# A change to a kernel

A Trainium2 kernel in Tile for eight cores. Each change is traced through the code before it is run; then its result is given, and at the end why.

## The inputs

From the reference program:

~~~python
kernel_name = 'mk_flamingo_gated_d1_seqx_r4_f8da83'
~~~

The reference program's inputs, by name, type and shape, before any split over the cores:

~~~text
x: bfloat16 [64, 128, 256]
ctx_1024: bfloat16 [64, 128, 256]
g_xattn: bfloat16 [1]
g_ffn: bfloat16 [1]
L0_ffn_w_router: bfloat16 [256, 16]
L0_ffn_b_router: bfloat16 [16]
L0_ffn_w1: bfloat16 [1024, 256]
L0_ffn_b1: bfloat16 [1024]
L0_ffn_w2: bfloat16 [256, 1024]
L0_ffn_b2: bfloat16 [256]
~~~

## The kernel

This version passes the check below.

~~~python
import numpy as np
from concourse import bass, mybir
from concourse.libnrt import get_dma_mask_from_physical, logical_to_physical_core_id, PhysicalAddress
BF = mybir.dt.bfloat16
F32 = mybir.dt.float32
ALU = mybir.AluOpType
AF = mybir.ActivationFunctionType
ENG = mybir.EngineType
NB, S, D, H, NH, NE = 8, 128, 256, 1024, 16, 16
NC = 8
BIG = -1.0e30
def input_shard_spec():
    sh = (("core_a", "core_b", "hbm"), None, None)
    return {"x": sh, "ctx_1024": sh}
def _consts(nc):
    import ml_dtypes
    ident = np.eye(128, dtype=np.float32)
    p = np.arange(128)
    par = np.stack([(p // 16) % 2 == 0, (p // 16) % 2 == 1], axis=1).astype(np.float32)
    ind = np.zeros((16, H), np.float32)
    for e in range(NE):
        ind[e, 64 * e:64 * (e + 1)] = 1.0
    return (
        nc.inline_tensor(ident.astype(ml_dtypes.bfloat16), "ident_c"),
        nc.inline_tensor(par, "par_c"),
        nc.inline_tensor(ind.astype(ml_dtypes.bfloat16), "ind_c"),
    )
def kernel(tc, ins, outs):
    nc = tc.nc
    out = outs[0]
    x_d, c_d = ins["x"], ins["ctx_1024"]
    ident_d, par_d, ind_d = _consts(nc)
    with (
        tc.sbuf_pool(name="const", bufs=1) as cp,
        tc.sbuf_pool(name="work", bufs=3) as wp,
        tc.sbuf_pool(name="pt", bufs=3) as ptp,
        tc.psum_pool(name="ps", bufs=2) as sp,
        tc.psum_pool(name="pm", bufs=1) as mp,
    ):
        ident = cp.tile([128, 128], BF, name="ident")
        par = cp.tile([128, 2], F32, name="par")
        ind = cp.tile([128, H], BF, name="ind")
        mks = [cp.tile([128, 128], BF, name=f"mk{i}") for i in range(3)]
        xt = [cp.tile([128, 2, D], BF, name=f"x{i}") for i in range(4)]
        vt = [cp.tile([128, 2, D + 16], BF, name=f"v{i}") for i in range(4)]
        w1n = cp.tile([128, 8, D], BF, name="w1n")
        w2n = cp.tile([128, 2, H], BF, name="w2n")
        wr = cp.tile([128, 2, NE], BF, name="wr")
        br = cp.tile([128, NE], BF, name="br")
        b2 = cp.tile([128, D], BF, name="b2")
        g = cp.tile([128, 2], BF, name="g")
        xv = x_d[:, :, :].rearrange("b s d -> s b d")
        cv = c_d[:, :, :].rearrange("b s d -> s b d")
        nc.gpsimd.memset(ind[:], 0.0)
        nc.sync.dma_start(out=xt[0][:, 0, :], in_=xv[:, 0, :])
        nc.sync.dma_start(out=ident[:], in_=ident_d[:, :])
        nc.sync.dma_start(out=vt[0][:, :, 0:D], in_=cv[:, 0:2, :])
        nc.sync.dma_start(out=par[:], in_=par_d[:, :])
        nc.sync.dma_start(out=xt[0][:, 1, :], in_=xv[:, 1, :])
        nc.sync.dma_start(out=w1n[:], in_=ins["L0_ffn_w1"][:, :].rearrange("(c p) d -> p c d", p=128))
        nc.sync.dma_start(out=xt[1][:], in_=xv[:, 2:4, :])
        nc.sync.dma_start(out=vt[1][:, :, 0:D], in_=cv[:, 2:4, :])
        nc.sync.dma_start(out=g[:, 0:1], in_=ins["g_xattn"][:].unsqueeze(0).to_broadcast([128, 1]))
        nc.sync.dma_start(out=g[:, 1:2], in_=ins["g_ffn"][:].unsqueeze(0).to_broadcast([128, 1]))
        nc.sync.dma_start(out=wr[:], in_=ins["L0_ffn_w_router"][:, :].rearrange("(c p) e -> p c e", p=128))
        nc.sync.dma_start(out=w2n[:], in_=ins["L0_ffn_w2"][:, :].rearrange("(c p) h -> p c h", p=128))
        nc.sync.dma_start(out=xt[2][:], in_=xv[:, 4:6, :])
        nc.sync.dma_start(out=br[:], in_=ins["L0_ffn_b_router"][:].unsqueeze(0).to_broadcast([128, NE]))
        nc.sync.dma_start(out=b2[:], in_=ins["L0_ffn_b2"][:].unsqueeze(0).to_broadcast([128, D]))
        nc.sync.dma_start(out=ind[1:17, :], in_=ind_d[:, :])
        nc.sync.dma_start(out=ind[0:1, :], in_=ins["L0_ffn_b1"][:].unsqueeze(0))
        nc.sync.dma_start(out=vt[2][:, :, 0:D], in_=cv[:, 4:6, :])
        nc.sync.dma_start(out=xt[3][:], in_=xv[:, 6:8, :])
        nc.sync.dma_start(out=vt[3][:, :, 0:D], in_=cv[:, 6:8, :])
        tg = cp.tile([128, 2], F32, name="tg")
        eps = cp.tile([128, 1], F32, name="eps")
        ones = cp.tile([128, 128], BF, name="ones")
        wrf = cp.tile([128, 2, NE], F32, name="wrf")
        wrh = cp.tile([128, 2, 2, NE], BF, name="wrh")
        w1T = cp.tile([128, 2, H], BF, name="w1T")
        w2T = cp.tile([128, 8, D], BF, name="w2T")
        recv = cp.tile([128, NC, NB, D], BF, name="recv")
        yo = [cp.tile([128, D], BF, name=f"yo{b}") for b in range(NB)]
        mv1 = [cp.tile([128, 2, 2], F32, name=f"mv1_{i}") for i in range(4)]
        nm1 = [cp.tile([128, 2], F32, name=f"nm1_{i}") for i in range(4)]
        rs1 = [cp.tile([128, 2], F32, name=f"rs1_{i}") for i in range(4)]
        xh = [cp.tile([128, D], BF, name=f"xh{b}") for b in range(NB)]
        bank = {"o": "a", "tx": "a", "lp": "a", "mT": "a", "hp0": "b", "tq": "b", "hp1": "c", "y": "d"}
        def mtile(name, tag=None):
            return mp.tile([128, 512], F32, name=name, tag=tag or bank[name])
        def mtile_bf(name, tag=None):
            return mp.tile([128, 1024], BF, name=name, tag=tag or bank[name])
        def X(b):
            return xt[b // 2][:, b % 2, :]
        def V(b):
            return vt[b // 2][:, b % 2, :]
        st = {}
        def ln1_stats_v(i, js=(0, 1)):
            for j in js:
                s6 = wp.tile([128, 6], F32, name="s6")
                nc.vector.bn_stats(s6[:], xt[i][:, j, :])
                nc.vector.bn_aggr(mv1[i][:, j, :], s6[:])
            w = slice(js[0], js[-1] + 1)
            nc.vector.tensor_scalar(nm1[i][:, w], mv1[i][:, w, 0], -1.0, None, ALU.mult)
        def ln1_stats_a(i, js=(0, 1)):
            w = slice(js[0], js[-1] + 1)
            nc.scalar.activation(rs1[i][:, w], mv1[i][:, w, 1], AF.Ln, bias=eps[:])
            nc.scalar.activation(rs1[i][:, w], rs1[i][:, w], AF.Exp, scale=-0.5)
        def ln1_stats(i, js=(0, 1)):
            ln1_stats_v(i, js)
            ln1_stats_a(i, js)
        def mvn(v):
            if ("mvn", v) not in st:
                st["mvn", v] = wp.tile([128, 2, 2], F32, name="mvn")
            return st["mvn", v]
        def ln1_next(b):
            s6 = wp.tile([128, 6], F32, name="s6")
            nc.vector.bn_stats(s6[:], X(b))
            yield
            mv = mvn(b - 4)
            nc.vector.bn_aggr(mv[:, 1, :], s6[:])
            yield
            nm = wp.tile([128, 1], F32, name="nmn")
            nc.vector.tensor_scalar(nm[:], mv[:, 1, 0:1], -1.0, None, ALU.mult)
            st["nm", b] = nm
            yield
        def ln1_apply(b, eng):
            i, j = b // 2, b % 2
            if b >= 4:
                eng.tensor_scalar(xh[b][:], X(b), st.pop(("nm", b))[:], st.pop(("rs", b))[:], ALU.add, ALU.mult)
                return
            eng.tensor_scalar(xh[b][:], X(b), nm1[i][:, j:j + 1], rs1[i][:, j:j + 1], ALU.add, ALU.mult)
        def T_pe(b):
            p = mtile_bf("tq")
            for c in range(2):
                nc.tensor.transpose(p[:, 128 * c:128 * c + 128], xh[b][:, 128 * c:128 * c + 128], ident[:])
            for c in range(2):
                nc.tensor.transpose(p[:, 256 + 128 * c:384 + 128 * c], V(b)[:, 128 * c:128 * c + 128], ident[:])
            st["tq", b] = p
        def T_ev(b):
            p = st.pop(("tq", b))
            kT = wp.tile([128, 2, 128], BF, name="kT")
            qT = wp.tile([128, 2, 2, 128], BF, name="qT")
            pq = p[:, 0:256].rearrange("p (c q) -> p c q", c=2)
            nc.vector.tensor_scalar(qT[:, :, 0, :], pq, par[:, 0:1], None, ALU.mult)
            yield
            nc.vector.tensor_scalar(qT[:, :, 1, :], pq, par[:, 1:2], None, ALU.mult)
            yield
            nc.vector.tensor_copy(kT[:], p[:, 256:512].rearrange("p (c q) -> p c q", c=2))
            st["qk", b] = (qT, kT)
            yield
        def S_pe(b):
            qT, kT = st.pop(("qk", b))
            ss = [sp.tile([128, 8, 128], F32, name="s") for _ in range(2)]
            for c in range(2):
                for t in range(2):
                    for g2 in range(2):
                        r = 32 * (2 * t + g2)
                        nc.tensor.matmul(
                            ss[t][:, 4 * g2 + 2 * c:4 * g2 + 2 * c + 2, :],
                            lhsT=kT[r:r + 32, c, :], rhs=qT[r:r + 32, c, :, :],
                            start=True, stop=True, tile_position=(r, 0))
            for t in range(2):
                st["s", b, t] = ss[t]
        def S_exp(b, t):
            P = ptp.tile([128, 8, 128], BF, name=f"P{t}")
            nc.scalar.activation(P[:], st.pop(("s", b, t))[:], AF.Exp, scale=0.25)
            st["P", b, t] = P
        def S_mask(b, t):
            P = st["P", b, t]
            nc.gpsimd.affine_select(out=P[:], in_=P[:], pattern=[[0, 8], [1, 128]], compare_op=ALU.is_ge,
                                    fill=0.0, base=0, channel_multiplier=-1)
        def PV_pe(b, t):
            if t == 0:
                st["o", b] = mtile("o")
            o = st["o", b]
            P = st.pop(("P", b, t))
            for i in range(8):
                g2, c, eo = (i >> 2) & 1, (i >> 1) & 1, i & 1
                h = 8 * c + 2 * (2 * t + g2) + eo
                rhs = V(b)[:, 16 * h:D + 16].rearrange("p (n d) -> p n d", d=16)[:, ::(16 - h), :]
                nc.tensor.matmul(o[:, 32 * h:32 * h + 32], lhsT=P[:, i, :], rhs=rhs, start=True, stop=True)
        def PV_ev(b):
            o = st.pop(("o", b))
            ov = o[:].rearrange("p (h n d) -> p h n d", h=16, n=2)
            a = wp.tile([128, D], BF, name="a")
            rd = wp.tile([128, 16, 1], F32, name="rd")
            nc.vector.reciprocal(rd[:], ov[:, :, 1, 0:1])
            yield
            nc.vector.scalar_tensor_tensor(a[:].rearrange("p (h d) -> p h d", h=16), ov[:, :, 0, :], tg[:, 0:1],
                                           rd[:].to_broadcast([128, 16, 16]), ALU.mult, ALU.mult)
            yield
            x1 = wp.tile([128, D], BF, name="x1")
            nc.vector.tensor_tensor(x1[:], a[:], X(b), ALU.add)
            st["x1", b] = [x1]
            yield
            s6 = wp.tile([128, 6], F32, name="s6f")
            mv = mvn(b)
            nc.vector.bn_stats(s6[:], x1[:])
            yield
            nc.vector.bn_aggr(mv[:, 0, :], s6[:])
            st["x1", b] += [mv]
            yield
            x1b = wp.tile([128, D], BF, name="x1b")
            nc.vector.tensor_tensor(x1b[:], x1[:], b2[:], ALU.add)
            st["x1b", b] = x1b
            yield
        def PV_rs(b):
            mv = st["x1", b][1]
            n = 2 if b + 4 < NB else 1
            lnv = wp.tile([128, 2], F32, name="lnv")
            rr = wp.tile([128, 2], F32, name="rr")
            r2g = wp.tile([128, 1], F32, name="r2g")
            mk = mks[b % 3]
            nc.scalar.activation(lnv[:, 0:n], mv[:, 0:n, 1], AF.Ln, bias=eps[:])
            nc.scalar.activation(rr[:, 0:n], lnv[:, 0:n], AF.Exp, scale=-0.5)
            r2 = rr[:, 0:1]
            if n == 2:
                st["rs", b + 4] = rr[:, 1:2]
            st["x1", b] += [r2, mk, r2g]
            yield
            nc.scalar.activation(mk[:, 0:1], lnv[:, 0:1], AF.Exp, scale=0.5)
            nc.scalar.activation(mk[:, 32:33], mv[:, 0, 0:1], AF.Copy)
            nc.scalar.activation(r2g[:], rr[:, 0:1], AF.Copy, scale=tg[:, 1:2])
            yield
        def X_pe(b):
            x1 = st["x1", b][0]
            p = mtile_bf("tx")
            for c in range(2):
                nc.tensor.transpose(p[:, 128 * c:128 * c + 128], x1[:, 128 * c:128 * c + 128], ident[:])
            st["tx", b] = p
        def X_ev(b):
            xT = wp.tile([128, 2, 128], BF, name="xT")
            nc.vector.tensor_copy(xT[:], st.pop(("tx", b))[:, 0:256].rearrange("p (c q) -> p c q", c=2))
            st["xT", b] = xT
        def R_pe(b):
            xT = st["xT", b]
            lp = mtile("lp")
            for c in range(2):
                for l in range(2):
                    nc.tensor.matmul(lp[:, 0:16], lhsT=xT[:, c, :], rhs=wrh[:, l, c, :], start=(c + l == 0),
                                     stop=(c + l == 2))
            st["lp", b] = lp
        def R_ev(b):
            _, _, r2, mk, _ = st["x1", b]
            lg = wp.tile([128, 16], F32, name="lg")
            nc.vector.scalar_tensor_tensor(lg[:], st.pop(("lp", b))[:, 0:16], r2, br[:], ALU.mult, ALU.add)
            yield
            m8 = wp.tile([128, 8], F32, name="m8")
            nc.vector.max(m8[:], lg[:])
            yield
            nc.vector.tensor_scalar(mk[:, 1:17], lg[:], m8[:, 3:4], BIG, ALU.is_lt, ALU.mult)
            yield
        def M_pe(b):
            p = mtile_bf("mT")
            nc.tensor.transpose(p[:, 0:128], st["x1", b][3][:], ident[:])
            st["mT", b] = p
        def M_ev(b):
            mT = wp.tile([128, 128], BF, name="mTs")
            nc.vector.tensor_copy(mT[:], st.pop(("mT", b))[:, 0:128])
            st["mTs", b] = mT
        def F1_pe(b, half):
            xT, mT = st["xT", b], st["mTs", b]
            hp = mtile(f"hp{half}")
            for jj in range(4):
                j = 4 * half + jj
                for c in range(2):
                    nc.tensor.matmul(hp[:, 128 * jj:128 * jj + 128], lhsT=w1T[:, c, 128 * j:128 * j + 128],
                                     rhs=xT[:, c, :], start=(c == 0), stop=False)
                nc.tensor.matmul(hp[:, 128 * jj:128 * jj + 128], lhsT=ind[:, 128 * j:128 * j + 128], rhs=mT[:],
                                 start=False, stop=True)
            st["hp", b, half] = hp
        def F1_ev(b, half):
            hT = wp.tile([128, 4, 128], BF, name=f"hT{half}")
            nc.scalar.activation(hT[:], st.pop(("hp", b, half))[:].rearrange("p (j q) -> p j q", j=4), AF.Relu)
            st["hT", b, half] = hT
        def F2_pe(b, half):
            if half == 0:
                st["y", b] = mtile("y")
            hT = st.pop(("hT", b, half))
            for jj in range(4):
                j = 4 * half + jj
                nc.tensor.matmul(st["y", b][:, 0:256], lhsT=hT[:, jj, :], rhs=w2T[:, j, :], start=(j == 0), stop=(j == 7))
        def F2_ev(b):
            _, _, _, _, r2g = st.pop(("x1", b))
            nc.vector.scalar_tensor_tensor(yo[b][:], st.pop(("y", b))[:, 0:256], r2g[:], st.pop(("x1b", b))[:], ALU.mult, ALU.add)
        def W1(c):
            p = mtile_bf("tw", "cd"[c])
            for j in range(8):
                nc.tensor.transpose(p[:, 128 * j:128 * j + 128], w1n[:, j, 128 * c:128 * c + 128], ident[:])
            nc.vector.tensor_copy(w1T[:, c, :], p[:])
        def W2(j2):
            p = mtile_bf("tw", "cd"[j2])
            for jj in range(4):
                j = 4 * j2 + jj
                for c in range(2):
                    nc.tensor.transpose(p[:, 256 * jj + 128 * c:256 * jj + 128 * c + 128],
                                        w2n[:, c, 128 * j:128 * j + 128], ident[:])
            nc.scalar.copy(w2T[:, 4 * j2:4 * j2 + 4, :], p[:].rearrange("p (j d) -> p j d", j=4))
        def WS():
            for k in range(2):
                p = mtile("ws", "cd"[k])
                for c in range(2):
                    nc.tensor.matmul(p[:], lhsT=ones[:], rhs=w1T[:, c, 512 * k:512 * k + 512], start=(c == 0),
                                     stop=(c == 1))
                nc.scalar.activation(ind[32:33, 512 * k:512 * k + 512], p[32:33, :], AF.Copy, scale=-256.0)
        def WR():
            p = mtile("wc", "a")
            for c in range(2):
                nc.tensor.matmul(p[:, 0:16], lhsT=ones[:], rhs=wr[:, c, :], start=(c == 0), stop=(c == 1))
            for c in range(2):
                nc.vector.tensor_tensor(wrf[:, c, :], wr[:, c, :], p[:, 0:16], ALU.subtract)
            nc.vector.tensor_copy(wrh[:, 0, :, :], wrf[:])
            nc.vector.tensor_tensor(wrh[:, 1, :, :], wrf[:], wrh[:, 0, :, :], ALU.subtract)
        def gates():
            nc.vector.tensor_scalar(tg[:], tg[:], 1.0, None, ALU.add)
            nc.vector.reciprocal(tg[:], tg[:])
            nc.vector.tensor_scalar(tg[:], tg[:], -2.0, 1.0, ALU.mult, ALU.add)
            nc.vector.tensor_scalar(b2[:], b2[:], tg[:, 1:2], None, ALU.mult)
        ovw = out[:, :, :].rearrange("(r b) s d -> s r b d", r=NC)
        phys = [logical_to_physical_core_id(n) for n in range(128)]
        def send(b):
            for arm in tc.SwitchCoreId([ENG.Pool, ENG.SP], n=128):
                r = arm.logical % 8
                root = phys[arm.logical - r]
                if r:
                    pa = PhysicalAddress.from_phys(root)
                    cc.remote_dma(recv[:, r, b, :], yo[b][:], remote_sem=cc.sems[b], pid=pa.pnc,
                                  routing_id=pa.rid, dma_engine_mask=get_dma_mask_from_physical(int(arm), root))
                else:
                    if b == 0:
                        cc.wait_entry_barrier(synchronizes=[])
                    nc.sync.dma_start(out=ovw[:, 0, b, :], in_=yo[b][:])
                    inc = sum(bin(get_dma_mask_from_physical(phys[arm.logical + q], root)).count("1")
                              for q in range(1, 8))
                    cc.wait_inc(cc.sems[b], inc, acquire=[recv[:, 1:8, b, :]])
                    nc.sync.dma_start(out=ovw[:, 1:8, b, :], in_=recv[:, 1:8, b, :])
        with tc.collective(replica_groups=[list(range(8))], shared_outs=[recv[:]], sems=NB) as cc:
            with tc.manual_schedule(engines={ENG.PE, ENG.Activation, ENG.DVE, ENG.Pool}):
                nc.vector.memset(eps[:], 1e-5)
                for m in mks:
                    nc.gpsimd.memset(m[:], 0.0)
                nc.vector.memset(ones[:], 1.0 / 256)
                nc.scalar.preload_act_table_set("natural_log_exp_and_others")
                for i in range(4):
                    nc.gpsimd.memset(vt[i][:, :, D:D + 16], 1.0)
                def go(g, n=9):
                    for _ in range(n):
                        if next(g, 1):
                            break
                ln1_stats(0, (0,))
                ln1_apply(0, nc.vector)
                ln1_stats(0, (1,))
                T_pe(0)
                go(T_ev(0))
                ln1_apply(1, nc.vector)
                S_pe(0)
                S_exp(0, 0)
                S_mask(0, 0)
                S_exp(0, 1)
                S_mask(0, 1)
                T_pe(1)
                ln1_stats_v(1)
                go(T_ev(1))
                ln1_stats_a(1)
                ln1_apply(2, nc.gpsimd)
                W1(0)
                S_pe(1)
                nc.scalar.activation(tg[:], g[:], AF.Exp, scale=2.0)
                S_exp(1, 0)
                S_mask(1, 0)
                S_exp(1, 1)
                ln1_apply(3, nc.gpsimd)
                S_mask(1, 1)
                gates()
                W1(1)
                PV_pe(0, 0)
                PV_pe(0, 1)
                pv = PV_ev(0)
                go(pv, 3)
                T_pe(2)
                te = T_ev(2)
                WR()
                W2(0)
                X_pe(0)
                go(te, 1)
                X_ev(0)
                go(te)
                S_pe(2)
                go(ln1_next(4))
                go(pv, 2)
                rs = PV_rs(0)
                go(rs, 1)
                R_pe(0)
                re = R_ev(0)
                S_exp(2, 0)
                S_mask(2, 0)
                go(re, 1)
                T_pe(3)
                te = T_ev(3)
                W2(1)
                go(rs, 1)
                S_exp(2, 1)
                go(te, 1)
                go(re, 1)
                go(te, 1)
                go(re, 1)
                go(te, 1)
                go(pv)
                WS()
                go(ln1_next(5))
                M_pe(0)
                M_ev(0)
                for v in range(1, NB + 1):
                    hv, hs, ht = v < NB, v + 2 < NB, v + 3 < NB
                    pv = te = re = rs = iter(())
                    if hv:
                        PV_pe(v, 0)
                        PV_pe(v, 1)
                        pv = PV_ev(v)
                    go(pv, 3)
                    F1_pe(v - 1, 0)
                    F1_ev(v - 1, 0)
                    if v + 3 < NB:
                        ln1_apply(v + 3, nc.gpsimd)
                    if v + 1 < NB:
                        S_mask(v + 1, 1)
                    if v >= 3:
                        send(v - 3)
                    if hs:
                        S_pe(v + 2)
                    if hv:
                        X_pe(v)
                        go(pv, 2)
                        X_ev(v)
                        rs = PV_rs(v)
                        go(rs, 1)
                    if v >= 2:
                        F2_ev(v - 2)
                    F1_pe(v - 1, 1)
                    F1_ev(v - 1, 1)
                    go(rs, 1)
                    if hv:
                        R_pe(v)
                        re = R_ev(v)
                    if hs:
                        S_exp(v + 2, 0)
                        S_mask(v + 2, 0)
                        S_exp(v + 2, 1)
                    if ht:
                        T_pe(v + 3)
                        te = T_ev(v + 3)
                    go(re, 1)
                    go(te, 1)
                    go(re, 1)
                    go(te, 1)
                    go(re, 1)
                    go(te, 1)
                    go(pv)
                    F2_pe(v - 1, 0)
                    F2_pe(v - 1, 1)
                    if hv:
                        M_pe(v)
                        M_ev(v)
                    if v + 5 < NB:
                        go(ln1_next(v + 5))
                F2_ev(NB - 1)
                send(NB - 2)
                send(NB - 1)
~~~

## The check

Each version is built for the chip and then run in the instruction-level simulator with its race detector on. The run must end, and the outputs must be finite and agree with the reference within bounds. A version can fail by a data race, a semaphore race, a deadlock, NaN or inf, wrong values, a read of memory that it has not written, or a refusal by the build. The simulator fills memory that was never written with NaN and refuses most reads of bytes that still belong to an earlier tile. Tile gives a tile its slot at its first write; tiles of one tag take their slots in the order in which the code first writes them, while other ready work may be reordered; a deadlock over slots is found when the kernel is built.

## Change 1, to the kernel above

~~~diff
--- before.py
+++ after.py
@@ -52,21 +52,22 @@
         xv = x_d[:, :, :].rearrange("b s d -> s b d")
         cv = c_d[:, :, :].rearrange("b s d -> s b d")
         nc.gpsimd.memset(ind[:], 0.0)
+        nc.scalar.preload_act_table_set("natural_log_exp_and_others")
         nc.sync.dma_start(out=xt[0][:, 0, :], in_=xv[:, 0, :])
         nc.sync.dma_start(out=ident[:], in_=ident_d[:, :])
         nc.sync.dma_start(out=vt[0][:, :, 0:D], in_=cv[:, 0:2, :])
         nc.sync.dma_start(out=par[:], in_=par_d[:, :])
         nc.sync.dma_start(out=xt[0][:, 1, :], in_=xv[:, 1, :])
+        nc.scalar.dma_start(out=wr[:], in_=ins["L0_ffn_w_router"][:, :].rearrange("(c p) e -> p c e", p=128))
         nc.sync.dma_start(out=w1n[:], in_=ins["L0_ffn_w1"][:, :].rearrange("(c p) d -> p c d", p=128))
+        nc.scalar.dma_start(out=g[:, 0:1], in_=ins["g_xattn"][:].unsqueeze(0).to_broadcast([128, 1]))
         nc.sync.dma_start(out=xt[1][:], in_=xv[:, 2:4, :])
+        nc.sync.dma_start(out=w2n[:], in_=ins["L0_ffn_w2"][:, :].rearrange("(c p) h -> p c h", p=128))
         nc.sync.dma_start(out=vt[1][:, :, 0:D], in_=cv[:, 2:4, :])
-        nc.sync.dma_start(out=g[:, 0:1], in_=ins["g_xattn"][:].unsqueeze(0).to_broadcast([128, 1]))
         nc.sync.dma_start(out=g[:, 1:2], in_=ins["g_ffn"][:].unsqueeze(0).to_broadcast([128, 1]))
-        nc.sync.dma_start(out=wr[:], in_=ins["L0_ffn_w_router"][:, :].rearrange("(c p) e -> p c e", p=128))
-        nc.sync.dma_start(out=w2n[:], in_=ins["L0_ffn_w2"][:, :].rearrange("(c p) h -> p c h", p=128))
+        nc.sync.dma_start(out=b2[:], in_=ins["L0_ffn_b2"][:].unsqueeze(0).to_broadcast([128, D]))
         nc.sync.dma_start(out=xt[2][:], in_=xv[:, 4:6, :])
         nc.sync.dma_start(out=br[:], in_=ins["L0_ffn_b_router"][:].unsqueeze(0).to_broadcast([128, NE]))
-        nc.sync.dma_start(out=b2[:], in_=ins["L0_ffn_b2"][:].unsqueeze(0).to_broadcast([128, D]))
         nc.sync.dma_start(out=ind[1:17, :], in_=ind_d[:, :])
         nc.sync.dma_start(out=ind[0:1, :], in_=ins["L0_ffn_b1"][:].unsqueeze(0))
         nc.sync.dma_start(out=vt[2][:, :, 0:D], in_=cv[:, 4:6, :])
@@ -85,7 +86,7 @@
         nm1 = [cp.tile([128, 2], F32, name=f"nm1_{i}") for i in range(4)]
         rs1 = [cp.tile([128, 2], F32, name=f"rs1_{i}") for i in range(4)]
         xh = [cp.tile([128, D], BF, name=f"xh{b}") for b in range(NB)]
-        bank = {"o": "a", "tx": "a", "lp": "a", "mT": "a", "hp0": "b", "tq": "b", "hp1": "c", "y": "d"}
+        bank = {"o": "a", "tx": "a", "lp": "a", "mT": "c", "hp0": "b", "tq": "b", "hp1": "c", "y": "d"}
         def mtile(name, tag=None):
             return mp.tile([128, 512], F32, name=name, tag=tag or bank[name])
         def mtile_bf(name, tag=None):
@@ -259,17 +260,18 @@
             mT = wp.tile([128, 128], BF, name="mTs")
             nc.vector.tensor_copy(mT[:], st.pop(("mT", b))[:, 0:128])
             st["mTs", b] = mT
-        def F1_pe(b, half):
+        def F1_pe(b, half, jjs=(0, 1, 2, 3)):
             xT, mT = st["xT", b], st["mTs", b]
-            hp = mtile(f"hp{half}")
-            for jj in range(4):
+            if jjs[0] == 0:
+                st["hp", b, half] = mtile(f"hp{half}")
+            hp = st["hp", b, half]
+            for jj in jjs:
                 j = 4 * half + jj
                 for c in range(2):
                     nc.tensor.matmul(hp[:, 128 * jj:128 * jj + 128], lhsT=w1T[:, c, 128 * j:128 * j + 128],
                                      rhs=xT[:, c, :], start=(c == 0), stop=False)
                 nc.tensor.matmul(hp[:, 128 * jj:128 * jj + 128], lhsT=ind[:, 128 * j:128 * j + 128], rhs=mT[:],
                                  start=False, stop=True)
-            st["hp", b, half] = hp
         def F1_ev(b, half):
             hT = wp.tile([128, 4, 128], BF, name=f"hT{half}")
             nc.scalar.activation(hT[:], st.pop(("hp", b, half))[:].rearrange("p (j q) -> p j q", j=4), AF.Relu)
@@ -290,16 +292,15 @@
                 nc.tensor.transpose(p[:, 128 * j:128 * j + 128], w1n[:, j, 128 * c:128 * c + 128], ident[:])
             nc.vector.tensor_copy(w1T[:, c, :], p[:])
         def W2(j2):
-            p = mtile_bf("tw", "cd"[j2])
+            p = mtile_bf("tw", "c")
             for jj in range(4):
                 j = 4 * j2 + jj
                 for c in range(2):
                     nc.tensor.transpose(p[:, 256 * jj + 128 * c:256 * jj + 128 * c + 128],
                                         w2n[:, c, 128 * j:128 * j + 128], ident[:])
             nc.scalar.copy(w2T[:, 4 * j2:4 * j2 + 4, :], p[:].rearrange("p (j d) -> p j d", j=4))
-        def WS():
-            for k in range(2):
-                p = mtile("ws", "cd"[k])
+        def WS(k):
+                p = mtile("ws", "d")
                 for c in range(2):
                     nc.tensor.matmul(p[:], lhsT=ones[:], rhs=w1T[:, c, 512 * k:512 * k + 512], start=(c == 0),
                                      stop=(c == 1))
@@ -341,7 +342,6 @@
                 for m in mks:
                     nc.gpsimd.memset(m[:], 0.0)
                 nc.vector.memset(ones[:], 1.0 / 256)
-                nc.scalar.preload_act_table_set("natural_log_exp_and_others")
                 for i in range(4):
                     nc.gpsimd.memset(vt[i][:, :, D:D + 16], 1.0)
                 def go(g, n=9):
@@ -376,17 +376,21 @@
                 W1(1)
                 PV_pe(0, 0)
                 PV_pe(0, 1)
+                WR()
                 pv = PV_ev(0)
-                go(pv, 3)
                 T_pe(2)
                 te = T_ev(2)
-                WR()
+                go(pv, 1)
+                go(te, 1)
+                go(pv, 1)
+                go(te, 1)
+                go(pv, 1)
+                go(te)
                 W2(0)
                 X_pe(0)
-                go(te, 1)
                 X_ev(0)
-                go(te)
                 S_pe(2)
+                WS(0)
                 go(ln1_next(4))
                 go(pv, 2)
                 rs = PV_rs(0)
@@ -407,7 +411,7 @@
                 go(re, 1)
                 go(te, 1)
                 go(pv)
-                WS()
+                WS(1)
                 go(ln1_next(5))
                 M_pe(0)
                 M_ev(0)
@@ -429,6 +433,7 @@
                         send(v - 3)
                     if hs:
                         S_pe(v + 2)
+                    F1_pe(v - 1, 1, (0, 1))
                     if hv:
                         X_pe(v)
                         go(pv, 2)
@@ -437,7 +442,7 @@
                         go(rs, 1)
                     if v >= 2:
                         F2_ev(v - 2)
-                    F1_pe(v - 1, 1)
+                    F1_pe(v - 1, 1, (2, 3))
                     F1_ev(v - 1, 1)
                     go(rs, 1)
                     if hv:
~~~

### Trace

1. Diff hunks in order.
 - Input loads: `preload_act_table_set` moves up before the DMAs. `wr` and `g[:, 0:1]` load from `nc.scalar`. `w2n` and `b2` load earlier on `nc.sync`. Tiles and shapes are unchanged.
 - `bank`: `mT` moves from tag "a" to tag "c" (pool `mp`, `bufs=1`).
 - `F1_pe`: takes `jjs`. The `hp` tile is made when `jjs[0] == 0` and stored in `st` at once.
 - `W2`: both halves use tag "c". `WS(k)`: one half per call, tag "d".
 - The old preload line is removed.
 - Prologue: `WR()` moves to directly after `PV_pe(0, 1)`, before `pv = PV_ev(0)`. `pv` and `te` steps are interleaved, and `WS(0)` follows `S_pe(2)`.
 - `WS()` becomes `WS(1)`.
 - Loop: `F1_pe(v - 1, 1, (0, 1))` goes before `X_pe(v)`, and `(2, 3)` stays at the old place.

2. PSUM budget. Pool `ps` has two slots of `[128, 8, 128]` F32, which is 4096 bytes, or two banks each: four banks. Pool `pm` has tags a, b, c, d at one 2 KiB bank each: four banks. The total is eight of eight. No new tag appears, since "tw" and "ws" are passed as names with an explicit tag. Space is unchanged.

3. Loads. Do the moved DMAs still write before the first read? `wr` is first read in `WR()`, `g` in the `tg` Exp, `w2n` in `W2(0)`, and `b2` in `gates()`. All of these are later in the code, and Tile generates the waits. The Trainium skill's DMA page says DMAs from SP and ACT are both HWDGE; these are plain copies without a cast or accumulate, so either issuer is legal. `g[:, 0:1]` and `g[:, 1:2]` are different columns, so two issuers do not conflict. The preload names the same table set as before. This closes.

4. `F1_pe` split. For v=1: `(0, 1)` creates `hp1`, and `j` = 4, 5 fill columns 0:256. Then `(2, 3)` gives `j` = 6, 7 and columns 256:512 of the same tile through `st["hp", b, half]`. `F1_pe(v - 1, 0)` uses the default tuple and creates `hp0`. Each 128-column group starts with `start=(c == 0)` and closes before the next group starts, so no open group loses its written-bits to another's start. What PE runs between the halves is `X_pe(v)`, on tag "a", another bank. `F1_ev` pops the tile after the second half. This closes.

5. Tag "c" sequence. Prologue: `W1(0)`, copied by DVE; `W2(0)`, copied by Activation; `W2(1)`, copied by Activation; `mT(0)`, copied by `M_ev(0)`. Each evacuation is written right after its fill. In the loop `hp1(v-1)` is evacuated by `F1_ev(v - 1, 1)`, and then `M_pe(v)` and `M_ev(v)` follow. In the next trip `hp1(v)` comes after `M_ev(v)`. The last trip, v=8, has `hv` false and no `mT`. Every occupant's last reader precedes the next occupant's first write. This closes.

6. Tag "d" sequence: `W1(1)` with its DVE copy, `WS(0)` with its activation, `WS(1)` with its activation, then `y(0)` in trip v=1. `y(0)` is read by `F2_ev(0)` in trip 2, before `F2_pe(1, 0)` there writes `y(1)`. `WS(0)` needs `w1T` for both `c`, written by `W1(0)` and `W1(1)` earlier. Its output is `ind[32:33, 0:512]`, a row not touched by the DMAs into rows 0:17 and covered earlier by the memset of `ind`. This closes.

7. Tag "a" in the prologue. Who holds it when `WR()` writes? `PV_pe(0, 0)` does `st["o", b] = mtile("o")` with `bank["o"] = "a"`, and sixteen matmuls over the two calls fill it. The next line is now `WR()`, which does `p = mtile("wc", "a")` and writes `p[:, 0:16]` by matmul. The pool has `bufs=1`, so `wc` needs the slot that `o(0)` holds.

8. When is `o(0)` released? Its readers are in `PV_ev(0)`: `nc.vector.reciprocal(rd[:], ov[:, :, 1, 0:1])` and the `scalar_tensor_tensor` reading `ov[:, :, 0, :]`. `PV_ev` is a generator, so `pv = PV_ev(0)` issues nothing. The reciprocal is issued at the first `go(pv, 1)`, and the second read at the second `go(pv, 1)`. Both lie after `WR()`. In the old code `go(pv, 3)` came before `WR()`, so both reads were already issued.

9. Does the order on DVE let the reciprocal go first? The block is `tc.manual_schedule(engines={ENG.PE, ENG.Activation, ENG.DVE, ENG.Pool})`, which names DVE and PE: their instructions keep the written order. `WR()` puts two `nc.vector.tensor_tensor(wrf[:, c, :], wr[:, c, :], p[:, 0:16], ALU.subtract)`, a copy and another subtract on DVE before the reciprocal. The first subtract reads `wc` and waits for its matmul on PE.

10. The cycle, edge by edge. The PE `wc` matmul waits for the slot of `o(0)`. The slot waits for the reciprocal and the `scalar_tensor_tensor` on DVE. These stand behind the `wrf` subtract in DVE's order. The subtract waits for the `wc` matmul.

11. Is there an escape? Could `wc` use a different bank? Its tag "a" is explicit and the pool has one buffer. Could `o(0)` be counted as released early? Release depends on all accessors, and two of them are still to come. Could `wc` overwrite `o(0)` and give wrong values instead? The slot allocator does not hand out a slot that is still held, so the first result is a stall rather than corruption. The one way out would be DVE being free to reorder, and the manual schedule lists DVE.

12. Remaining interleave, briefly. `T_pe(2)` uses tag "b", last freed by `T_ev(1)`. The alternating `go(pv, 1)` and `go(te, 1)` issue three `pv` steps before `X_pe(0)`, so `x1` exists. `X_pe(0)` takes tag "a" after those steps. `S_pe(2)` needs `st["qk", 2]`, set by the final `go(te)`. Both score slots are freed by `S_exp(1, 0)` and `S_exp(1, 1)` earlier. There is no second fault here.

13. Weighing. The splits of `F1_pe` and `WS` and the bank moves keep each fill ahead of its evacuation and the next fill. The moved `WR()` does not: it asks for bank "a" while `o(0)` still has DVE readers written later on the same ordered engine. The cycle exists on every schedule that respects the written order, and no data race or wrong value precedes it, because the slot is never granted. The forecast is a deadlock over the single slot of tag "a", expected when the kernel is built.

Verdict before the run: it deadlocks (chance of passing: 5 in 100).

### Result

The version deadlocked.

~~~text
concourse.bass_interp.DeadlockException: Deadlock detected!
Tile wc_320 (needed by I-321, InstMatmult from kernel.py::311) is waiting for a slot of tag 'a' of pool 'pm' (bufs=1); all of that tag's slots are held by o_303.
If the tiles on a line above must be live at the same time, raise bufs= for their tag or give some of them another tag.
Core 0, ins I-322, InstMatmult from kernel.py::311 deadlocked waiting for instruction I-321, InstMatmult from kernel.py::311 to start in instruction I-322
Core 0, ins I-323, InstTensorTensor from kernel.py::313 deadlocked waiting for instruction I-322, InstMatmult from kernel.py::311 to complete in instruction I-323
Core 0, ins I-324, InstTensorTensor from kernel.py::313 deadlocked waiting for instruction I-323, InstTensorTensor from kernel.py::313 to start in instruction I-324
Core 0, ins I-325, InstTensorCopy from kernel.py::314 deadlocked waiting for instruction I-323, InstTensorTensor from kernel.py::313 to complete in instruction I-325
Core 0, ins I-325, InstTensorCopy from kernel.py::314 deadlocked waiting for instruction I-324, InstTensorTensor from kernel.py::313 to complete in instruction I-325
Core 0, ins I-326, InstTensorTensor from kernel.py::315 deadlocked waiting for instruction I-324, InstTensorTensor from kernel.py::313 to complete in instruction I-326
Core 0, ins I-326, InstTensorTensor from kernel.py::315 deadlocked waiting for instruction I-323, InstTensorTensor from kernel.py::313 to complete in instruction I-326
Core 0, ins I-326, InstTensorTensor from kernel.py::315 deadlocked waiting for instruction I-325, InstTensorCopy from kernel.py::314 to complete in instruction I-326
Core 0, ins I-328, InstMatmult from kernel.py::137 deadlocked waiting for instruction I-322, InstMatmult from kernel.py::311 to start in instruction I-328
Core 0, ins I-329, InstMatmult from kernel.py::137 deadlocked waiting for inst
~~~

## Trying a fix

Steps 7 to 10 hold: wc_320, needed by I-321, wants tag 'a' of 'pm' while o_303 holds it, and subtract I-323 waits on I-322. The message is cut at I-329. With wc on tag 'a', WR() must not fall between o's fill and reads; before PV_pe(0, 0) it stays early, in an empty bank.

~~~diff
--- before.py
+++ after.py
@@ -375,7 +375,7 @@
                 gates()
                 W1(1)
+                WR()
                 PV_pe(0, 0)
                 PV_pe(0, 1)
-                WR()
                 pv = PV_ev(0)
                 T_pe(2)
~~~

The wc tile becomes the first occupant of tag 'a', and both subtracts that read it are written before PV_pe(0, 0) asks for the slot. X_pe(0) still follows the two reads of o(0). The inputs wr and ones are written earlier, and no bank is added, so the total stays eight. A fault in the moved preload, the F1 split or tags 'b' to 'd' could still be hidden, but their orders close when recounted. Chance of passing: 91 in 100.

The patched version passed the check.

The pass confirms that the slot wait of wc was the fault and that no other fault stopped this version; the patched version was not run on a chip. The patch cures the fault and keeps the early `WR()`. It has one cost: `PV_pe(0, 0)` now waits for both subtracts that read `wc`. `WR()` between the last `go(te)` and `W2(0)` would also serve by the code.

## Why change 1 failed

A tag with `bufs=1` passes to its next tile only after every reader of the present one, and engines in `tc.manual_schedule` keep the written order. A reader written on its engine behind work that waits for the new tile can therefore never free the slot. The order of the reads comes from the code, and the message names the slot. In the passing kernel `go(pv, 3)` stood before `WR()`, so both reads of `o(0)` were already written.

On a chip. The build stops while the instructions are being ordered, so no program exists and nothing reaches a chip.

The trace in hindsight. Steps 7 to 10 decided it, and they hold. The message confirms the slot edge and the edge from matmul to subtract; the reads of `o(0)` on DVE are placed by the code. The answer of step 11, that a stall comes and not corruption, is borne out: the slot was refused. The patched version keeps the split of `F1_pe` and the moved `mT`, `W2` and `WS` tags, and it passes, which fits steps 4 to 6 and the finding of step 12 that there is no second fault.

To carry over. When a helper that first writes a tile of a `bufs=1` tag is moved earlier in a manually ordered block, check that no read of the slot's present holder is left behind work that waits for the helper's tile, counting a generator's reads at its `go` calls and not where it is created.
